# A change to a kernel

A Trainium2 kernel in raw Bass. Each change is traced through the code before it is run; then its result is given, and at the end why.

## The inputs

The reference program's inputs, by name, type and shape:

~~~text
L0_attn_inputs: float32 [1, 2048, 1024]
L0_attn_conv_w: float32 [3, 1024, 768]
L0_attn_conv_b: float32 [768]
L0_attn_wq: float32 [256, 16, 64]
L0_attn_bq: float32 [16, 64]
L0_attn_wk: float32 [256, 16, 64]
L0_attn_bk: float32 [16, 64]
L0_attn_wv: float32 [256, 16, 64]
L0_attn_bv: float32 [16, 64]
L0_attn_wo: float32 [16, 64, 256]
L0_attn_bo: float32 [256]
L0_attn_proj_w: float32 [256, 1024]
L0_attn_proj_b: float32 [1024]
L0_ffn_weight: float32 [1024, 1024]
L0_ffn_bias: float32 [1024]
L0_ffn_gate_w: float32 [8, 1024]
L0_ffn_in_channel_scale: float32 [8, 1024]
L0_ffn_out_channel_scale: float32 [8, 1024]
~~~

## The kernel

This version passes the check below. Parts that the changes do not touch are left out, as marked.

~~~python
from collections import namedtuple
from contextlib import ExitStack
import concourse.bass as bass
from concourse import mybir
F32 = mybir.dt.float32
F32R = mybir.dt.float32r
ALU = mybir.AluOpType
ACT = mybir.ActivationFunctionType
AX = mybir.AxisListType
P = 128
T = 2048
D = 1024
KD = D // P
# ... lines 14 to 18 left out
TAPS = 3
# ... lines 20 to 26 left out
HALF = 512
FTOK = 256
FT = FTOK // P
NG = T // FTOK
# ... lines 31 to 41 left out
def late(g):
    return isinstance(g, int) and g == NG - 1
def exists(g):
    return not isinstance(g, int) or 0 <= g < NG
SET_UP = ("first_loaded", "gate_loaded", "bias_loaded", "scales_loaded", "rows_zeroed", "adder_scales", "bias_halved", "w_signed")
# ... lines 47 to 52 left out
TensorSteps = namedtuple("TensorSteps", "transposes logits logits_back routing in_scale normed body")
def feed_forward(nc, sems, set_up, turn, src, dst, w_t, bias, gate_t, ics, ocs, ident, X, conv, sb, banks):
    tag = f"f{turn + 1}"
    def sem(name):
        return sems.enter_context(nc.semaphore(f"{tag}_{name}"))
    first_loaded, gate_loaded, bias_loaded, scales_loaded, rows_zeroed, adder_scales, bias_halved, w_signed = set_up
# ... lines 59 to 66 left out
    s_full, scaled, hi_done, lo_done = sem("s_full"), sem("scaled"), sem("hi_done"), sem("lo_done")
    o_full, o_copied = sem("o_full"), sem("o_copied")
    m_full, m_scaled = sem("m_full"), sem("m_scaled")
    res_loaded = [sem(f"res_loaded{t}") for t in range(FT)]
    res_biased, y_done = sem("res_biased"), sem("y_done")
# ... lines 72 to 90 stand in the diff
    logT = sb("logT", [P, FTOK])
    four_to_one = sb("four_to_one", [P, E])
    rt4 = sb("rt4", [P, FT, P])
    rT = sb("rT", [P, 2, FTOK], F32R)
# ... lines 95 to 103 left out
    if X is not None:
# ... lines 105 to 115 left out
    Xp = None if X is None else X[:].rearrange("p k (s m) -> p k s m", s=4)
    p_t, p_n, p_r, p_o, p_s, p_m = banks
# ... lines 118 to 121 left out
    def sync(sp):
# ... lines 123 to 129 left out
        def load_gate():
            sp.wait_ge(rows_zeroed, 1 + 2 * turn)
            sp.dma_start(gateT[:, 0:KD * E].rearrange("p (k e) -> p k e", e=E),
                         gate_t.rearrange("(k p) e -> p k e", p=P)).then_inc(gate_loaded, 16)
# ... lines 134 to 138 left out
        def load_w(s):
            sp.dma_start(w_raw[:, 2 * s:2 * s + 2, :], wv[s]).then_inc(w_loaded[s], 16)
        def load_bias():
            sp.dma_start(hbias[:], bias.partition_broadcast(P)).then_inc(bias_loaded, 16)
# ... lines 143 to 149 left out
        def body(g, p):
            if X is not None and late(g):
                sp.wait_ge(t_full, 4 * NG)
# ... lines 153 to 162 left out
        def stored():
            for count in y_stored:
                sp.wait_ge(count, 16 * (NG // 2) + 1)
        return SyncSteps(load_x, load_tiles, load_gate, load_scales, load_w, load_bias, load_res, store, stored, body)
    def pool(pool):
# ... lines 168 to 174 left out
        def zero_routing():
            pool.memset(rt4[:], 0.0).then_inc(consts, 1)
            if X is not None:
                pool.memset(Xp[:, :, :, 0:1], 0.0).then_inc(consts, 1)
                pool.memset(Xp[:, :, :, ROW - 1:ROW], 0.0).then_inc(consts, 1)
        def halve_bias():
            pool.wait_ge(bias_loaded, 16 + 16 * turn)
            pool.tensor_scalar(hbias[:], hbias[:], 0.5, None, ALU.mult).then_inc(bias_halved, 1)
# ... lines 183 to 186 left out
            pool.wait_ge(ln_var, g + 1)
            pool.tensor_tensor(rstd[:], vpe[:], minus_half[:], ALU.pow).then_inc(ln_rstd, 1)
        def differences(g):
# ... lines 190 to 196 stand in the diff
            if exists(g + 3):
                power(g + 3)
            if X is not None and exists(g - 1):
                pool.wait_ge(n_var, g)
                pool.tensor_tensor(nrstd[:], nvpe[:], minus_half[:], ALU.pow).then_inc(n_rstd, 1)
            for q in range(4):
                t, h = q // 2, slice(q % 2 * HALF, q % 2 * HALF + HALF)
                pool.wait_ge(res_loaded[t], 16 * g + 16)
                pool.tensor_tensor(res[:, t, h], res[:, t, h], hbias[:, h], ALU.add).then_inc(res_biased, 1)
                pool.wait_ge(res_biased, 4 * g + q + 1)
                pool.wait_ge(m_scaled, 4 * g + q + 1)
                pool.tensor_tensor(y[:, p, t, h], y[:, p, t, h], res[:, t, h], ALU.add).then_inc(y_done, 1)
                if q == 3 and X is not None and exists(g - 1) and not late(g):
                    differences(g - 1)
                if q == 0 and X is not None and late(g):
                    conv.outer_sum(pool, 0)
                    conv.outer_sum(pool, 1)
                if q >= 2 and X is not None and late(g):
                    t = q - 2
                    pool.wait_ge(n_var, NG + t)
                    pool.tensor_tensor(nrstd[:, t:t + 1], nvpe[:, t:t + 1], minus_half[:, t:t + 1], ALU.pow).then_inc(n_rstd, 1)
        return PoolSteps(zero_gate, zero_scales, set_half, zero_routing, power, halve_bias, body)
    def vector(dve):
# ... lines 220 to 223 left out
        def constants():
            dve.tensor_reduce(four_to_one[:], ident[:].rearrange("p (q r) -> p r q", q=4)[:, 0:E, :], AX.X, ALU.add).then_inc(adder_scales, 1)
# ... lines 226 to 240 left out
        def mean_var(g):
# ... lines 242 to 248 left out
            dve.tensor_scalar(vpe[:], mv[:, :, 1], EPS, None, ALU.add).then_inc(ln_var, 1)
# ... lines 250 to 273 left out
        def softmax(g):
# ... lines 275 to 277 left out
            dve.tensor_reduce(r_max[:], log, AX.X, ALU.max).then_inc(sm_step, 1)
            dve.wait_ge(sm_step, 6 * g + 1)
            dve.tensor_tensor(r_exp[:], log, r_max[:].unsqueeze(2).broadcast_to([P, FT, E]),
                              ALU.subtract).then_inc(sm_step, 1)
            dve.wait_ge(sm_exp, g + 1)
            dve.tensor_reduce(r_sum[:], r_exp[:], AX.X, ALU.add).then_inc(sm_step, 1)
# ... lines 284 to 286 left out
            dve.tensor_tensor(r_exp[:], r_exp[:], r_max[:].unsqueeze(2).broadcast_to([P, FT, E]),
                              ALU.mult).then_inc(sm_step, 1)
# ... lines 289 to 296 left out
        def scale(g, p, k):
            bank = scale_bank(g, k)
            dve.wait_ge(s_full, 8 * g + k + 1)
            dve.tensor_tensor(bank[:, FTOK:HALF], xT[p][:, k, :], bank[:, 0:FTOK], ALU.mult).then_inc(scaled, 1)
        def low(g, p, k):
            dve.wait_ge(hi_done, 8 * g + k + 1)
            wait(dve, m_full, 4 * g - 4)
            dve.tensor_tensor(a_lo[p][:, k, :], scale_bank(g, k)[:, FTOK:HALF], a_hi[p][:, k, :].bitcast(F32),
                              ALU.subtract).then_inc(lo_done, 1)
        def out_stats(g, p):
# ... lines 307 to 319 left out
            dve.tensor_scalar(nvpe[:], nmv[:, :, 1], EPS, None, ALU.add).then_inc(n_var, 1)
# ... lines 321 to 327 left out
        def last_stats(t):
            g, p = NG - 1, (NG - 1) % 2
            dve.wait_ge(y_done, 4 * g + 2 * t + 2)
            dve.wait_ge(y_normed, NG + t)
# ... lines 332 to 334 left out
            dve.wait_ge(n_stats, NG + t)
            dve.memset(wait_cell[:], 0.0)
            dve.bn_aggr(nmv[:, t, :], nst6[:, t]).then_inc(n_mean, 1)
            dve.wait_ge(n_mean, NG + t)
            dve.wait_ge(n_rstd, NG + t)
            dve.tensor_scalar(nvpe[:, t:t + 1], nmv[:, t, 1:2], EPS, None, ALU.add).then_inc(n_var, 1)
        def last_normalise(t):
            dve.wait_ge(n_rstd, NG + t + 1)
            dve.tensor_scalar(res[:, t, :], y[:, (NG - 1) % 2, t, :], nmv[:, t, 0:1], nrstd[:, t:t + 1],
                              ALU.subtract, ALU.mult).then_inc(y_normed, 1)
        def differences(copied, first, count):
            quads = slice(first + 1, first + 1 + count)
            dve.wait_ge(n_copied, copied + 1)
            for to, of in ((2, 0), (3, 1)):
                dve.tensor_tensor(Xp[:, :, to, quads], Xp[:, :, to, quads], Xp[:, :, of, quads], ALU.subtract)
        def body(g, p):
            for q in range(4):
                if q == 0 and X is not None and exists(g - 1):
# ... lines 353 to 363 left out
                if q == 2 and X is not None and exists(g - 1):
                    out_normalise(g - 1, 1 - p)
                if q == 3 and exists(g + 1):
# ... lines 367 to 376 stand in the diff
                dve.wait_ge(m_full, 4 * g + q + 1)
                dve.wait_ge(o_copied, 4 * g + q + 1)
                if q == 0:
                    if X is not None:
                        wait(dve, n_full, 4 * g - 3)
                    else:
                        wait(dve, y_stored[p], 8 * (g - p) + 1)
                dve.tensor_tensor(y[:, p, q // 2, q % 2 * HALF:q % 2 * HALF + HALF], p_m[:, q % 2, :],
                                  oscale[:, q % 2, :], ALU.mult).then_inc(m_scaled, 1)
        return VectorSteps(start, constants, tile_stats, mean_var, stats, normalise_tile, normalise, round_scales, part_scales,
                           softmax, scale, low, None if X is None else last_stats, None if X is None else last_normalise,
                           None if X is None else differences, body)
    def scalar(act):
        def copy_t(g, p, q):
            act.wait_ge(t_full, 4 * g + q + 1)
            wait(act, scaled, 8 * g - 16 + 2 * q + 2)
            bank = p_n if early(g) and q % 2 else p_t
            act.copy(xT[p][:, 2 * q:2 * q + 2, :], bank[:].rearrange("p (k t) -> p k t", k=2)).then_inc(t_copied, 1)
        def copy_logits(g):
            act.wait_ge(l_full, g + 1)
            act.copy(logT[:], p_r[:, 0:FTOK]).then_inc(l_copied, 1)
# ... lines 398 to 400 left out
        def copy_routing(g, p):
            act.wait_ge(r_full, g + 1)
            act.copy(rT[:, p, :], p_r[:, 0:FTOK]).then_inc(r_copied, 1)
        def high(g, p, k):
            act.wait_ge(scaled, 8 * g + k + 1)
            wait(act, m_full, 4 * g - 4)
            act.copy(a_hi[p][:, k, :], scale_bank(g, k)[:, FTOK:HALF]).then_inc(hi_done, 1)
# ... lines 408 to 410 left out
        def copy_normed(g, c):
            act.wait_ge(n_full, 4 * g + c + 2)
            k0 = c % 2 * 4
            bank = p_t if late(g) and c % 2 else p_n
            quads = bass.ds(g * (FTOK // 4) + (c // 2 * 32 + 1), 32)
            act.copy(Xp[:, k0:k0 + 4, :, quads], bank[:].rearrange("p (k s m) -> p k s m", k=4, s=4)).then_inc(n_copied, 1)
        def body(g, p):
            for q in range(4):
                act.wait_ge(o_full, 4 * g + q + 1)
                wait(act, m_scaled, 4 * g + q - 1)
                act.mul(oscale[:, q % 2, :], p_o[:], 0.5).then_inc(o_copied, 1)
# ... lines 422 to 446 left out
    def tensor(pe):
# ... lines 448 to 509 left out
        def normed(g, p, c):
            pe.wait_ge(y_normed, g + 2 + (late(g) and c // 2))
            wait(pe, n_copied, 4 * g + c + 1 - (late(g) and c > 0))
            if late(g):
                pe.wait_ge(t_copied, 4 * NG)
            bank = p_t if late(g) and c % 2 else p_n
            for j in range(4):
                k = c % 2 * 4 + j
                normalised = res[:, c // 2, :] if late(g) else y[:, p, c // 2, :]
                planes = bank[:, j * P:j * P + P].rearrange("p (s m) -> p m s", s=4)
                last = pe.transpose(planes, normalised[:, k * P:k * P + P], ident[:].rearrange("p (m s) -> p m s", s=4))
            last.then_inc(n_full, 1)
        def body(g, p):
            for q in range(4):
# ... lines 524 to 537 left out
                if q == 3 and X is not None and exists(g - 1):
                    for c in range(4):
                        normed(g - 1, 1 - p, c)
# ... lines 541 to 545 left out
                else:
# ... lines 547 to 553 left out
                        logits_back(g + 2)
                    if not first:
                        product(g, p, q, 4, KD)
                if q and exists(g + 3):
# ... lines 558 to 564 stand in the diff
                return nc.alloc_sbuf_tensor_at("f1_w_raw", shape, dt, offset=conv.at)
# ... lines 566 to 572 stand in the diff
            def _(sp):
                f = first.sync(sp)
                f.load_tiles()
                f.load_x(1, 1)
# ... lines 577 to 582 left out
                f.load_w(2)
                f.load_w(3)
                for t in range(FT):
# ... lines 586 to 591 stand in the diff
            def _(pool):
                f = first.pool(pool)
                f.zero_gate()
# ... lines 595 to 602 left out
            @block.vector
            def _(dve):
# ... lines 605 to 614 left out
                for k in range(KD):
                    f.scale(0, 0, k)
                    if k:
                        f.low(0, 0, k - 1)
                f.low(0, 0, KD - 1)
                f.normalise(2, 0)
# ... lines 621 to 628 stand in the diff
            @block.scalar
            def _(act):
                f = first.scalar(act)
# ... lines 632 to 642 left out
                for k in range(KD):
                    f.high(0, 0, k)
                f.copy_logits(1)
                for k in range(4, KD):
# ... lines 647 to 651 left out
                for c in range(4):
                    f.copy_normed(NG - 1, c)
            @block.tensor
            def _(pe):
# ... lines 656 to 665 left out
                    f.in_scale(0, 0, k)
                f.logits(1, 1)
                for k in range(2, KD):
# ... lines 669 to 676 stand in the diff
STAGES = 3
RING = 3
# ... lines 679 to 684 stand in the diff
    def __init__(self, nc, sems, at, conv_w):
        def sem(name):
            return sems.enter_context(nc.semaphore(f"c_{name}"))
        def sb(name, shape, dt=F32, offset=None):
            size = 4
            for n in shape[1:]:
                size *= n
            if offset is None:
                offset = self.end
                self.end += -(-size // 32) * 32
            return nc.alloc_sbuf_tensor_at(f"c_{name}", shape, dt, offset=offset)
        self.at = self.end = at
# ... lines 697 to 713 stand in the diff
    def first_split_high(self, act, c):
        act.wait_ge(self.chunk_used, 16 * (UNITS_C - 1) + c // KQ * 8 + c % KQ + 1)
        act.wait_ge(self.first_taken, 2 * NCH + c + 1)
# ... lines 717 to 719 left out
    def first_split_low(self, dve, c):
        high, low = (x[:, c, :].rearrange("p (t s m) -> p t s m", t=GT, s=4) for x in self.xs)
        tokens = by_tile(self.Y[:, c, :, 0:GTOK // 4])
        dve.wait_ge(self.xs_hi, c + 1)
# ... lines 724 to 729 stand in the diff
            sp.wait_ge(self.filter_ready, 2 * (n - 2) + 2)
        elif n >= 2 * NCH + 2:
            sp.wait_ge(self.sum_made, 2 * (n - 2 - 2 * NCH) + 2)
        taps = slice(0, TAPS, 1 if j < 2 else 2)
        sp.dma_start(self.raw[:, h, taps, :], self.conv_w[c, h, :, taps, :]).then_inc(self.raw_loaded[h], 16)
    def outer_scale(self, act, n):
        h = n % 2
        act.wait_ge(self.raw_loaded[h], 16 * (n // 2) + 16)
        act.mul(self.raw[:, h, 2, :], self.raw[:, h, 2, :], 4.0).then_inc(self.outer_scaled, 1)
    def outer_sum(self, pool, n):
# ... lines 740 to 742 left out
        else:
            pool.wait_ge(self.raw_loaded[h], 16 * (n // 2) + 16)
        pool.tensor_tensor(self.raw[:, h, 0, :], self.raw[:, h, 0, :], self.raw[:, h, 2, :], ALU.add).then_inc(self.outer_made, 1)
# ... lines 746 to 761 stand in the diff
    w_loaded, w_hi, w_lo = sem("w_loaded"), sem("w_hi"), sem("w_lo")
    raw_loaded, outer_made, sum_made = conv.raw_loaded, conv.outer_made, conv.sum_made
    filter_high, filter_ready, chunk_used = conv.filter_high, conv.filter_ready, conv.chunk_used
# ... lines 765 to 771 stand in the diff
        Xp = X[:].rearrange("p k (s m) -> p k s m", s=4)
        def plane(k, s, first=1):
            return Xp[:, k, s, first:first + QUADS4]
        def refill(r):
            return 4 * (r // 8) + r % 4, r // 4 % 2
# ... lines 777 to 787 stand in the diff
                    sp.wait_ge(y_final, c + 1)
                    sp.wait_ge(first_taken, 2 * NCH + c + 1)
                    sp.wait_ge(y_added, 5 * c + 5)
                    sp.dma_start(Yd[c], Y[:, c].rearrange("p s m -> p (s m)")).then_inc(y_stored, 16)
            for c in range(NCH - 2, NCH):
# ... lines 793 to 795 left out
                sp.dma_start(Yd[c], Y[:, c].rearrange("p s m -> p (s m)")).then_inc(y_stored, 16)
        @block.gpsimd
        def _(pool):
            def shift(k):
                wait(pool, plane_step, 7 * k - 5)
                pool.tensor_tensor(room[:, 0], plane(k, 3, 0), plane(k, 1, 0), ALU.add).then_inc(shifted, 1)
                wait(pool, plane_step, 7 * k - 3)
                pool.tensor_tensor(room[:, 1], plane(k, 0, 2), plane(k, 0), ALU.subtract).then_inc(shifted, 1)
            for k in range(KD):
                conv.outer_sum(pool, k + 2)
                shift(k)
            for n in range(KD + 2, 2 * NCH):
# ... lines 808 to 810 left out
        @block.scalar
        def _(act):
            def high(n, f):
                i, h = 2 * n + f, n % 2
                if n < 4 * NCH:
                    act.wait_ge(sum_made, i - 4 * NCH + 1)
                    source = p_u[:, 2 * h + f, :]
# ... lines 818 to 824 stand in the diff
                act.copy(vh[:, 0, k, :], plane(k, 0)).then_inc(data_hi, 1)
                act.copy(vh[:, 1, k, :], plane(k, 3)).then_inc(data_hi, 1)
            def third_high(r):
                k, f = refill(r)
                act.wait_ge(chunk_used, 16 * (2 * NCH - 1) + r + 1)
                act.copy(vh[:, f, k, :], plane(k, 1 + f)).then_inc(data_hi, 1)
            def take(n):
                j, c = n // NCH, n % NCH
                act.wait_ge(chunk_used, 16 * n + 16)
                if j == 0:
                    wait(act, first_taken, n)
                    act.mul(room[:, 2], p_m[:, n % 2, 1, :], 1.0 / 24).then_inc(second_taken, 1)
# ... lines 837 to 840 left out
                if j == 1:
# ... lines 842 to 845 left out
                    act.activation(room[:, 1], p_m[:, n % 2, 1, :], ACT.Identity, bias=ncb[:, c:c + 1], scale=-1.0 / 6).then_inc(second_taken, 1)
# ... lines 847 to 883 left out
            for n in range(4 * NCH + 2, PAIRS):
                for f in range(2):
                    high(n, f)
                if n % 2 and n >= 4 * NCH + 5:
                    m = (n - 4 * NCH - 5) // 2
                    act.wait_ge(w_loaded, 16 * len(w_parts))
# ... lines 890 to 902 stand in the diff
                dve.scalar_tensor_tensor(p_u[:, 1, :], room[:, 0], 4.0, w, ALU.mult, ALU.add).then_inc(plane_step, 1)
                dve.scalar_tensor_tensor(p0, p0, -3.0, r, ALU.mult, ALU.add).then_inc(plane_step, 1)
                dve.scalar_tensor_tensor(r, r, -5.0, room[:, 1], ALU.mult, ALU.add).then_inc(plane_step, 1)
                dve.wait_ge(plane_step, done + 2)
                dve.scalar_tensor_tensor(p1, p1, -4.0, p_u[:, 1, :], ALU.mult, ALU.add).then_inc(plane_step, 1)
                dve.wait_ge(plane_step, done + 3)
                dve.tensor_tensor(w, p_u[:, 0, :], p0, ALU.subtract).then_inc(plane_step, 1)
                dve.tensor_tensor(p0, p_u[:, 0, :], p0, ALU.add).then_inc(plane_step, 1)
            def sums(n):
                h = n % 2
                dve.wait_ge(outer_made, n + 1)
                if n < 2 * NCH + 2:
                    dve.wait_ge(plane_step, 7 * KD)
                else:
                    dve.wait_ge(filter_ready, 2 * n - 2)
                dve.tensor_tensor(p_u[:, 2 * h, :], raw[:, h, 0, :], raw[:, h, 1, :], ALU.add).then_inc(sum_made, 1)
                dve.tensor_tensor(p_u[:, 2 * h + 1, :], raw[:, h, 0, :], raw[:, h, 1, :], ALU.subtract).then_inc(sum_made, 1)
            def finish(n, f):
                i, h = 2 * n + f, n % 2
                if n < 2 * NCH:
                    conv.first_filter(dve, n, f)
                else:
                    dve.wait_ge(filter_high, i - 4 * NCH + 1)
                    source = p_u[:, 2 * h + f, :] if n < 4 * NCH else raw[:, h, 2 * f, :]
                    dve.tensor_tensor(ring[:, i % RING, 1, :], source, ring[:, i % RING, 0, :].bitcast(F32),
                                      ALU.subtract).then_inc(filter_ready, 1)
            def second_low(r):
                k, f = refill(r)
                dve.wait_ge(data_hi, 2 * k + f + 1)
                dve.wait_ge(chunk_used, 16 * (NCH - 1) + r + 1)
                dve.tensor_tensor(vl[:, f, k, :], plane(k, 3 * f), vh[:, f, k, :].bitcast(F32), ALU.subtract).then_inc(data_ready, 1)
            def third_low(r):
                k, f = refill(r)
                dve.wait_ge(data_hi, 16 + r + 1)
                dve.tensor_tensor(vl[:, f, k, :], plane(k, 1 + f), vh[:, f, k, :].bitcast(F32), ALU.subtract).then_inc(data_ready, 1)
            def add(n):
                j, c = n // NCH, n % NCH
                first, second = p_m[:, n % 2, 0, :], p_m[:, n % 2, 1, :]
                if j == 0:
                    dve.wait_ge(second_taken, n + 1)
                    dve.scalar_tensor_tensor(Y[:, c, 0], first, 1.0 / 24, room[:, 2], ALU.mult, ALU.add)
                    dve.scalar_tensor_tensor(Y[:, c, 3], first, 1.0 / 24, room[:, 2], ALU.mult, ALU.subtract).then_inc(first_taken, 1)
                if j == 1:
                    dve.wait_ge(second_taken, n + 1)
                    dve.scalar_tensor_tensor(second, first, -1.0 / 6, room[:, 1], ALU.mult, ALU.subtract).then_inc(y_added, 1)
                    dve.scalar_tensor_tensor(first, first, -1.0 / 6, room[:, 0], ALU.mult, ALU.add).then_inc(y_added, 1)
                    dve.wait_ge(y_scaled, c + 1)
                    dve.wait_ge(y_added, 5 * c + 1)
                    dve.tensor_tensor(Y[:, c, 1], second, Y[:, c, 1], ALU.add).then_inc(y_added, 1)
                    dve.tensor_tensor(Y[:, c, 3], second, Y[:, c, 3], ALU.add).then_inc(y_added, 1)
                    dve.wait_ge(y_added, 5 * c + 2)
                    dve.tensor_tensor(Y[:, c, 0], first, Y[:, c, 0], ALU.add).then_inc(y_added, 1)
                    dve.tensor_tensor(Y[:, c, 2], first, Y[:, c, 2], ALU.add).then_inc(first_taken, 1)
                if j == 2:
                    dve.wait_ge(chunk_used, 16 * n + 16)
                    dve.wait_ge(y_added, 5 * c + 5)
# ... lines 959 to 966 stand in the diff
                    add((n - 3) // 2)
                finish(n, 1)
                if n - 2 < KD:
# ... lines 970 to 973 left out
            for n in range(2 * NCH, 4 * NCH):
# ... lines 975 to 977 left out
                finish(n, 0)
# ... lines 979 to 981 left out
                if n % 2:
                    add((n - 3) // 2)
                finish(n, 1)
# ... lines 985 to 990 left out
            for n in range(4 * NCH, PAIRS):
# ... lines 992 to 1001 left out
                if n % 2 and n >= 4 * NCH + 5:
# ... lines 1003 to 1005 left out
                    dve.tensor_tensor(low, whole, high.bitcast(F32), ALU.subtract).then_inc(w_lo, 1)
# ... lines 1007 to 1010 left out
        @block.tensor
        def _(pe):
# ... lines 1013 to 1023 left out
            def product(n, h, f, q):
                j, c = n // NCH, n % NCH
                i, k = 4 * n + 2 * h + f, KQ * h + q
                slot, cols = i % RING, slice(q * P, q * P + P)
                start, stop = h == 0 and q == 0, h == 1 and q == KQ - 1
# ... lines 1029 to 1038 stand in the diff
                    last = pe.matmul(out, ring[:, slot, 1, cols], vh[:, f, k, :], start=False, stop=stop)
                last.then_inc(chunk_used, 1)
            for n in range(UNITS_C):
                for h in range(2):
                    if n == 0:
                        for q in range(KQ):
                            for f in range(2):
                                product(n, h, f, q)
                    else:
                        for f in range(2):
                            if h == 0:
                                bank_taken(n, f)
                            for q in range(KQ):
# ... lines 1052 to 1068 left out
    after = [("wo", 0, m) for m in range(WC)]
    if not last:
        for n, part in enumerate((0, 2, 1, 3)):
            rounds[14 + n].append(("qk", 1, part))
        after = [("v", 1, n) for n in range(2 * GT)] + after
# ... lines 1074 to 1079 left out
    rounds, after = general(first, last)
# ... lines 1081 to 1085 left out
SECOND_FROM_CONV = dict(xT0=0, ics_hi=12288, rt4=16384, ocs_hi=20480, rT=24576, logT=26624, xT1=32768, ocs3=61440, ocs_raw=61440, a_hi0=65536, ics3=73728, ics_raw=73728,
                        a_lo0=77824, res=112640, oscale=120832, hbias=124928, a_hi1=129024, a_lo1=137216)
SECOND_SMALL = 94368
def attention_phase(nc, block, sems, conv, Yd, x1, x2, x_room, x_at, wp, bq, bk, bv, bo, bp, ident, second_phase):
    def sem(name):
        return sems.enter_context(nc.semaphore(f"a_{name}"))
# ... lines 1092 to 1106 left out
    with ExitStack() as ctx:
        def sb(name, shape, offset, dt=F32):
            return nc.alloc_sbuf_tensor_at(f"a_{name}", shape, dt, offset=conv.at + offset)
        def ps(name, shape):
            return ctx.enter_context(nc.psum_tensor(f"a_{name}", shape, F32))
        hi, lo = {}, {}
        for n, name in enumerate(WEIGHTS):
            for part, w in enumerate((hi, lo)):
                w[name] = x_room[:, 2 * n + part, 0:WC * HE].rearrange("p (c n) -> p c n", c=KH if name == "wo" else WC)
# ... lines 1116 to 1119 left out
        bps = sb("bps", [P, D], 28672)
# ... lines 1121 to 1124 left out
        residual = sb("residual", [P, 2, D], 86016)
# ... lines 1126 to 1128 left out
        wp_raw = sb("wp_raw", [P, WC, D], 96256)
        lo["wp"] = sb("wp_lo", [P, WC, D], 96256, F32R)
        hi["wp"] = sb("wp_hi", [P, WC, D], 104448, F32R)
        oT = [sb("oT_hi", [P, KH, GTOK], 112640, F32R), sb("oT_lo", [P, KH, GTOK], 129024, F32R)]
        small = conv.end - conv.at
        bqs, bks, bvs, bos = (sb(n, [P, w], small + 32 * i) for i, (n, w) in enumerate((("bqs", KH), ("bks", KH), ("bvs", KH), ("bos", WC))))
        mask = sb("mask", [P, P], small + 128)
        order = conv.room[:, 2, 0:P]
        p_s, p_t, p_g = ps("p_s", [P, 2, HALF]), ps("p_t", [P, 2, HALF]), ps("p_g", [P, 2, HALF])
        p_o = ps("p_o", [P, 2, HALF])
        small_at = [conv.at + SECOND_SMALL]
        def second_sb(name, shape, dt=F32):
            if name in SECOND_AT:
                offset = x_at + SECOND_AT[name]
# ... lines 1143 to 1151 left out
        second = second_phase(second_sb, (p_s[:, 0, :], p_s[:, 1, :], p_t[:, 0, :], p_t[:, 1, :], p_o, p_g))
        Yp = Yd.rearrange("c p (s m) -> c p s m", s=4)
# ... lines 1154 to 1167 left out
        def _(sp):
# ... lines 1169 to 1172 left out
            def load_x(g, t):
                n, room, before = place(g, t)
                if n < 2:
                    sp.wait_ge(x_stored[n], 64 * before + 1)
                for s, rows in enumerate(plane_rows):
                    sp.dma_start(room[rows, :], x1v[g, t, s]).then_inc(x_loaded[n], 16)
            def store_x(g, t):
                n, room, before = place(g, t)
                sp.wait_ge(x_summed[n], 2 * before + 2)
                for s, rows in enumerate(plane_rows):
                    sp.dma_start(x2v[g, t, s], room[rows, :]).then_inc(x_stored[n], 16)
            for to, of in ((bqs, bq), (bks, bk), (bvs, bv), (bos, bo)):
                sp.dma_start(to[:], of).then_inc(bias_loaded, 16)
# ... lines 1186 to 1188 left out
            sp.wait_ge(conv.chunk_used, 16 * UNITS_C)
# ... lines 1190 to 1229 left out
            sp.wait_ge(gen_full, number(AG - 1, False, True, ("wo", 0, WC - 1)) + 1)
# ... lines 1231 to 1243 left out
        def _(pool):
            s2 = second.pool(pool)
            pool.wait_ge(conv.first_taken, NCH)
            for a in range(4):
                rows = slice(32 * a, 32 * a + 32)
                wait(pool, mask_made, 3 * a)
                pool.memset(order[:], 0.0).then_inc(mask_made, 1)
# ... lines 1251 to 1255 left out
                pool.tensor_copy(mask[rows, :], order[rows, :]).then_inc(mask_made, 1)
            pool.wait_ge(proj_loaded, 2 * 16)
            def add_bias(g, t):
                n, room, before = place(g, t)
                pool.wait_ge(x_loaded[n], 64 * before + 64)
                pool.tensor_tensor(room, room, bps[:], ALU.add).then_inc(x_biased[n], 1)
            def body(g, first, last):
# ... lines 1263 to 1269 left out
                for u in range(UNITS):
                    pool.wait_ge(sum_inverted, UNITS * g + u + 1)
                    r = u % SLOTS
                    pool.tensor_tensor(s[:, r], s[:, r], sums[:, r].unsqueeze(2).broadcast_to([P, 4, P]),
                                       ALU.mult).then_inc(probs_ready, 1)
# ... lines 1275 to 1291 left out
        def _(act):
# ... lines 1293 to 1296 left out
            def take(g, count, bank, step):
                what, offset, i = step
                p = p_g[:, bank, :]
                if what == "qk" and i % 2 == 0:
# ... lines 1301 to 1303 left out
                    act.activation(q[:, c // 2 % 2, c % 2, :], p, ACT.Identity, bias=bqs[:, c:c + 1]).then_inc(q_ready, 1)
                if what == "v":
                    act.wait_ge(gen_full, count)
                    wait(act, pv_done, UNITS * (g + offset))
                    act.copy(v[:, i // 2, i % 2 * HALF:i % 2 * HALF + HALF], p).then_inc(v_ready, 1)
                if what == "wo":
                    act.wait_ge(gen_full, count)
                    act.activation(oo[0][:, i, :], p, ACT.Identity, bias=bos[:, i:i + 1]).then_inc(oo_hi, 1)
# ... lines 1312 to 1320 left out
            def body(g, first, last):
                rounds, after = general(first, last)
                for u in range(ROUNDS):
# ... lines 1324 to 1349 left out
                    if u >= V_LAG + 3 and (u - V_LAG - 3) % 4 == 0:
# ... lines 1351 to 1354 left out
                        for i in range(2):
                            act.activation(oT[0][:, 2 * quad + i, :], p_o[:, i, :], ACT.Identity,
                                           bias=bvs[:, 2 * quad + i:2 * quad + i + 1]).then_inc(o_hi, 1)
# ... lines 1358 to 1384 left out
        def _(dve):
# ... lines 1386 to 1394 left out
            def take(g, count, bank, step):
                what, offset, i = step
                p = p_g[:, bank, :]
                if what == "qk" and i % 2 == 1:
# ... lines 1399 to 1401 left out
                    dve.tensor_scalar(kk[:, c // 2 % 2, c % 2, :], p, bks[:, c:c + 1], None, ALU.add).then_inc(k_ready, 1)
                if what == "wo":
                    dve.wait_ge(oo_hi, WC * (g + offset) + i + 1)
                    dve.scalar_tensor_tensor(oo[1][:, i, :], p, bos[:, i:i + 1], oo[0][:, i, :].bitcast(F32),
                                             ALU.add, ALU.subtract).then_inc(oo_lo, 1)
                if what == "proj":
                    n, room, before = place(g + offset, i // 2)
                    dve.wait_ge(gen_full, count)
                    dve.wait_ge(x_biased[n], before + 1)
                    cols = room[:, i % 2 * HALF:i % 2 * HALF + HALF]
                    dve.tensor_tensor(cols, p, cols, ALU.add).then_inc(x_summed[n], 1)
# ... lines 1413 to 1417 left out
            def body(g, first, last):
                rounds, after = general(first, last)
                for u in range(ROUNDS):
                    if u < UNITS:
# ... lines 1422 to 1424 left out
                        dve.tensor_tensor(s[:, r], p_s[:, u % 2, :].rearrange("p (h t) -> p h t", h=4),
                                          mask[:].unsqueeze(1).broadcast_to([P, 4, P]), ALU.add).then_inc(s_masked, 1)
                        dve.wait_ge(s_masked, n + 1)
                        dve.tensor_reduce(sums[:, r], s[:, r], AX.X, ALU.max).then_inc(s_max, 1)
                        dve.wait_ge(s_max, n + 1)
                        dve.tensor_scalar(nmx[:, r], sums[:, r], -SCALE, None, ALU.mult).then_inc(s_bias, 1)
# ... lines 1431 to 1437 left out
                    if T_LAG <= u < UNITS + T_LAG:
# ... lines 1439 to 1441 left out
                        dve.tensor_copy(pt[:, w % SLOTS].rearrange("p h t -> p (h t)"), p_t[:, w % 2, :]).then_inc(pt_copied, 1)
# ... lines 1443 to 1457 left out
                    if u >= V_LAG + 3 and (u - V_LAG - 3) % 4 == 0:
                        quad = (u - V_LAG - 3) // 4
                        for i in range(2):
                            c = 2 * quad + i
                            dve.wait_ge(o_hi, KH * g + c + 1)
                            dve.scalar_tensor_tensor(oT[1][:, c, :], p_o[:, i, :], bvs[:, c:c + 1], oT[0][:, c, :].bitcast(F32),
                                                     ALU.add, ALU.subtract).then_inc(o_lo, 1)
                if first:
                    dve.wait_ge(wp_hi, 1)
                    dve.tensor_tensor(lo["wp"][:], wp_raw[:], hi["wp"][:].bitcast(F32), ALU.subtract).then_inc(wp_lo, 1)
# ... lines 1468 to 1486 left out
        def _(pe):
# ... lines 1488 to 1500 left out
            def product(g, bank, step):
# ... lines 1502 to 1507 left out
                if what == "v":
                    pe.wait_ge(xs_lo, NCH * g + NCH)
                    tokens, cols = slice(i // 2 * P, i // 2 * P + P), slice(i % 2 * HALF, i % 2 * HALF + HALF)
# ... lines 1511 to 1514 left out
                if what == "proj":
                    pe.wait_ge(oo_lo, WC * g + WC)
                    tokens, cols = slice(i // 2 * P, i // 2 * P + P), slice(i % 2 * HALF, i % 2 * HALF + HALF)
# ... lines 1518 to 1606 left out
def macaron_kernel(nc, x, conv_w, conv_b, wq, bq, wk, bk, wv, bv, wo, bo, wp, bp, w_t, bias, gate_t, ics, ocs, out):
    x1 = nc.dram_tensor("x_after_ffn1", (T, D), F32).ap()
    x2 = nc.dram_tensor("x_after_attention", (T, D), F32).ap()
    conv_out = nc.dram_tensor("conv_out", (NCH, P, T), F32).ap()
    with ExitStack() as sems, ExitStack() as ctx:
        ident = ctx.enter_context(nc.sbuf_tensor("ident", [P, P], F32))
        zeroed = sems.enter_context(nc.semaphore("zeroed"))
        set_up = [sems.enter_context(nc.semaphore(f"f_{name}")) for name in SET_UP]
        with nc.Block() as block:
            @block.gpsimd
            def _(pool):
                pool.memset(ident[:], 0.0).then_inc(zeroed, 1)
                pool.wait_ge(zeroed, 1)
                pool.affine_select(out=ident[:], in_=ident[:], compare_op=ALU.not_equal, fill=1.0, base=0,
                                   pattern=[[-1, P]], channel_multiplier=1)
        x_at = nc.sbuf_base
# ... lines 1623 to 1633 stand in the diff
    import concourse.bacc as _bacc
    from concourse import mybir as _mybir
    from concourse.bass_utils import run_bass_kernel_spmd as _run
# ... lines 1637 to 1641 left out
    laid = {
        "x": a["attn_inputs"].reshape(T, D),
        "conv_w": a["attn_conv_w"].reshape(TAPS, 2, KQ, P, NCH, P).transpose(4, 1, 3, 0, 2, 5).reshape(NCH, 2, P, TAPS, KQ * P),
        "conv_b": columns(a["attn_conv_b"]),
        "wq": chunked(a["attn_wq"], WC), "bq": columns(a["attn_bq"]),
        "wk": chunked(a["attn_wk"], WC), "bk": columns(a["attn_bk"]),
        "wv": chunked(a["attn_wv"], WC), "bv": columns(a["attn_bv"]),
        "wo": chunked(a["attn_wo"].reshape(HE, W), KH), "bo": columns(a["attn_bo"]),
        "wp": chunked(a["attn_proj_w"], WC), "bp": a["attn_proj_b"],
        "w_t": a["ffn_weight"].T, "bias": a["ffn_bias"], "gate_t": a["ffn_gate_w"].T,
# ... lines 1652 to 1655 left out
    for name, value in laid.items():
        value = _np.ascontiguousarray(value)
        arrays[f"in_{name}_dram"] = value
        args.append(nc.dram_tensor(f"in_{name}_dram", value.shape, _mybir.dt.from_np(value.dtype), kind="ExternalInput").ap())
    args.append(nc.dram_tensor("out_0_dram", (T, D), _mybir.dt.float32, kind="ExternalOutput").ap())
# ... lines 1661 to 1663 left out
~~~

## The check

Each version is built for the chip and then run in the instruction-level simulator with its race detector on. The run must end, and the outputs must be finite and agree with the reference within bounds. A version can fail by a data race, a semaphore race, a deadlock, NaN or inf, wrong values, a read of memory that it has not written, or a refusal by the build. The simulator fills memory that was never written with NaN and refuses most reads of bytes that still belong to an earlier tile.

## Change 1, to the kernel above

~~~diff
--- before.py
+++ after.py
@@ -72,19 +72,21 @@
     y_stored = [sem(f"y_stored{p}") for p in range(2)]
     if X is not None:
         n_stats, n_mean, n_var, n_rstd, y_normed = (sem(n) for n in ("n_stats", "n_mean", "n_var", "n_rstd", "y_normed"))
-        n_full, n_copied = sem("n_full"), sem("n_copied")
+        n_full, n_copied, differenced = sem("n_full"), sem("n_copied"), sem("differenced")
     srcv = src.rearrange("(g t p) d -> g p t d", p=P, t=FT)
     dstv = dst.rearrange("(g t p) d -> g p t d", p=P, t=FT)
     wv = w_t.rearrange("(s k p) o -> s p k o", k=2, p=P)
     wsign, w_raw = sb("wsign", [P, KD, D], F32R), sb("w_raw", [P, KD, D])
-    a_hi = [sb(f"a_hi{p}", [P, KD, FTOK], F32R) for p in range(2)]
-    a_lo = [sb(f"a_lo{p}", [P, KD, FTOK], F32R) for p in range(2)]
+    a_hi = [sb("a_hi0", [P, KD, FTOK], F32R)]
+    a_lo = [sb("a_lo0", [P, KD, FTOK], F32R)]
     xT = [sb(f"xT{p}", [P, KD, FTOK]) for p in range(2)]
     xin = sb("xin", [P, 2, FT, D])
+    ics3 = sb("ics3", [P, D], F32R)
+    a_hi.append(sb("a_hi1", [P, KD, FTOK], F32R))
+    a_lo.append(sb("a_lo1", [P, KD, FTOK], F32R))
     y = sb("y", [P, 2, FT, D])
     res = sb("res", [P, FT, D])
     oscale = sb("oscale", [P, 2, HALF])
-    ics3 = sb("ics3", [P, D], F32R)
     ocs3 = sb("ocs3", [P, D], F32R)
     hbias = sb("hbias", [P, D])
     gateT = sb("gateT", [P, (KD - 1) * E + QROWS])
@@ -190,7 +192,8 @@
             quads = bass.ds(g * (FTOK // 4) + 1, FTOK // 4)
             pool.wait_ge(n_copied, 4 * g + 5)
             for to, of in ((2, 0), (3, 1)):
-                pool.tensor_tensor(Xp[:, :, to, quads], Xp[:, :, to, quads], Xp[:, :, of, quads], ALU.subtract)
+                last = pool.tensor_tensor(Xp[:, :, to, quads], Xp[:, :, to, quads], Xp[:, :, of, quads], ALU.subtract)
+            last.then_inc(differenced, 1)
         def body(g, p):
             if first_round(g):
                 pool.wait_ge(bias_halved, 1 + turn)
@@ -367,10 +370,15 @@
                     low(g + 1, 1 - p, KD - 1)
                 if q == 3 and exists(g + 4):
                     stats(g + 4, p)
-                if q == 2 and X is not None and late(g):
-                    dve.wait_ge(scaled, 8 * NG)
-                    for i in range(RING):
-                        conv.first_filter(dve, i // 2, i % 2)
+                if q == 1 and X is not None and late(g):
+                    dve.wait_ge(differenced, NG - 2)
+                    conv.first_data(dve, Xp, 0, 0)
+                    conv.first_data(dve, Xp, 1, 0)
+                if q in (1, 2) and X is not None and late(g):
+                    for f in range(2):
+                        conv.first_filter(dve, q - 1, f)
+                if q in (2, 3) and X is not None and late(g):
+                    conv.first_data(dve, Xp, q, 0)
                 if q == 3 and X is not None and late(g):
                     last_stats(0)
                     last_normalise(0)
@@ -558,7 +566,7 @@
                     transposes(g + 3, 1 - p, (0, 1, 3)[q - 1])
         return TensorSteps(transposes, logits, logits_back, routing, in_scale, normed, body)
     return Phase(sync, pool, vector, scalar, tensor)
-def first_phase(nc, sems, set_up, x, x1, w_t, bias, gate_t, ics, ocs, ident, X, conv):
+def first_phase(nc, sems, set_up, x, x1, w_t, bias, gate_t, ics, ocs, ident, X, conv, conv_banks):
     with ExitStack() as ctx:
         def sb(name, shape, dt=F32):
             if name == "w_raw":
@@ -566,7 +574,9 @@
             return ctx.enter_context(nc.sbuf_tensor(f"f1_{name}", shape, dt))
         def ps(name, shape):
             return ctx.enter_context(nc.psum_tensor(f"f1_{name}", shape, F32))
-        banks = tuple(ps(name, [P, HALF]) for name in ("p_t", "p_n", "p_r", "p_o")) + (ps("p_s", [P, 2, HALF]), ps("p_m", [P, 2, HALF]))
+        p_s = conv_banks[:, 0]
+        banks = (ps("p_t", [P, HALF]), ps("p_n", [P, HALF]), conv_banks[:, 1, 0, :], conv_banks[:, 1, 1, :], p_s, ps("p_m", [P, 2, HALF]))
+        Xp = X[:].rearrange("p k (s m) -> p k s m", s=4)
         first = feed_forward(nc, sems, set_up, 0, x, x1, w_t, bias, gate_t, ics, ocs, ident, X, conv, sb, banks)
         with nc.Block() as block:
             @block.sync
@@ -586,6 +596,8 @@
                     f.load_res(0, t)
                 f.load_x(3, 1)
                 group_loop(sp, f.body)
+                conv.load(sp, 2)
+                conv.load(sp, 3)
                 f.store(NG - 1, (NG - 1) % 2)
                 f.stored()
             @block.gpsimd
@@ -621,8 +633,12 @@
                 f.softmax(1)
                 f.stats(3, 1)
                 group_loop(dve, f.body)
+                conv.first_data(dve, Xp, 4, 0)
                 f.last_stats(1)
+                conv.first_data(dve, Xp, 5, 0)
                 f.last_normalise(1)
+                conv.first_data(dve, Xp, 6, 0)
+                conv.first_data(dve, Xp, 7, 0)
                 f.differences(4 * (NG - 1), (NG - 2) * (FTOK // 4), FTOK // 4)
                 for t in range(FT):
                     f.differences(4 * (NG - 1) + 2 * t + 2, (NG - 1) * (FTOK // 4) + t * (P // 4), P // 4)
@@ -669,8 +685,12 @@
                     f.in_scale(0, 0, k)
                 f.logits_back(1)
                 group_loop(pe, f.body)
-                for c in range(4):
-                    f.normed(NG - 1, (NG - 1) % 2, c)
+                for k in range(KD):
+                    for n in range(2):
+                        conv.first_product(pe, p_s[:, n, 0:EARLY], k, n)
+                    if k in (0, 4):
+                        f.normed(NG - 1, (NG - 1) % 2, k // 2)
+                        f.normed(NG - 1, (NG - 1) % 2, k // 2 + 1)
 QUADS4 = T // 4
 ROW = QUADS4 + 2
 KQ = KD // 2
@@ -679,6 +699,7 @@
 PAIRS = STAGES * NCH * 2
 ENTRIES = 2 * PAIRS
 UNITS_C = STAGES * NCH
+EARLY = (NG - 2) * (FTOK // 4)
 def by_tile(planes):
     return planes.rearrange("p s (t m) -> p t s m", t=GT)
 class Convolution:
@@ -697,17 +718,17 @@
         self.vh = sb("vh", [P, 2, KD, QUADS4], F32R)
         self.vf = sb("vf", [P, 2, KD, QUADS4], F32, self.end)
         self.vl = sb("vl", [P, 2, KD, QUADS4], F32R)
+        self.raw = sb("raw", [P, 2, TAPS, KQ * P])
         self.ring_f = sb("ring_f", [P, RING, 2, KQ * P], F32, self.end)
         self.ring = sb("ring", [P, RING, 2, KQ * P], F32R)
         self.room = sb("room", [P, 3, QUADS4])
-        self.raw = sb("raw", [P, 2, TAPS, KQ * P])
         self.Y = sb("Y", [P, NCH, 4, QUADS4])
         self.cb, self.ncb = sb("cb", [P, NCH]), sb("ncb", [P, NCH])
         self.conv_w = conv_w
         self.raw_loaded = [sem(f"raw_loaded{h}") for h in range(2)]
         self.outer_scaled, self.outer_made, self.sum_made = sem("outer_scaled"), sem("outer_made"), sem("sum_made")
         self.filter_high, self.filter_ready = sem("filter_high"), sem("filter_ready")
-        self.chunk_used = sem("chunk_used")
+        self.chunk_used, self.data_ready = sem("chunk_used"), sem("data_ready")
         self.first_taken, self.y_final, self.y_stored = sem("first_taken"), sem("y_final"), sem("y_stored")
         self.xs = [sb("xs_hi", [P, NCH, GTOK], F32R, at), sb("xs_lo", [P, NCH, GTOK], F32R, at + 4 * 2 * KD * QUADS4)]
         self.xs_hi, self.xs_lo = sem("xs_hi"), sem("xs_lo")
@@ -724,6 +745,23 @@
         dve.tensor_tensor(low, tokens, high.bitcast(F32), ALU.subtract).then_inc(self.xs_lo, 1)
     def used(self, i):
         return 8 * (i // 2 + 1) if i < 4 else 4 * (i + 1)
+    def half(self, i):
+        slot, part = ((0, 0), (1, 0), (0, 1), (1, 1), (2, 0), (2, 1))[i % (2 * RING)]
+        return self.ring_f[:, slot, part, :]
+    def slot_free(self, i):
+        last = 2 * PAIRS // STAGES
+        return self.used(last - (4, 3, 1)[i - last] if i < last + RING else i - RING)
+    def first_data(self, dve, Xp, k, part):
+        cols = slice(EARLY, QUADS4) if part else slice(0, EARLY)
+        quads = slice(cols.start + 1, cols.stop + 1)
+        for f in range(2):
+            dve.scalar_tensor_tensor(self.vf[:, f, k, cols], Xp[:, k, 2, quads], -2.0 if f else 2.0, Xp[:, k, 3, quads],
+                                     ALU.mult, ALU.add).then_inc(self.data_ready, 1)
+    def first_product(self, pe, out, k, f):
+        i, q = k // KQ * 2 + f, k % KQ
+        pe.wait_ge(self.filter_ready, i + 1)
+        pe.wait_ge(self.data_ready, 2 * k + f + 1)
+        pe.matmul(out, self.half(i)[:, q * P:q * P + P], self.vf[:, f, k, 0:EARLY], start=k == 0, stop=k == KD - 1)
     def load(self, sp, n):
         j, c, h = n // (2 * NCH), n // 2 % NCH, n % 2
         if 2 <= n < 2 * NCH + 2 or n >= 4 * NCH + 2:
@@ -746,16 +784,16 @@
     def first_filter(self, dve, n, f):
         i, h = 2 * n + f, n % 2
         dve.wait_ge(self.outer_made, n + 1)
-        if i >= RING:
-            dve.wait_ge(self.chunk_used, self.used(i - RING))
-        dve.scalar_tensor_tensor(self.ring_f[:, i % RING, 0, :], self.raw[:, h, 1, :], -2.0 if f else 2.0, self.raw[:, h, 0, :],
+        if i >= 2 * RING:
+            dve.wait_ge(self.chunk_used, self.used(i - 2 * RING))
+        dve.scalar_tensor_tensor(self.half(i), self.raw[:, h, 1, :], -2.0 if f else 2.0, self.raw[:, h, 0, :],
                                  ALU.mult, ALU.add).then_inc(self.filter_ready, 1)
-def conv_phase(nc, block, sems, conv, conv_b, Yd, X, attention_weights, x_room):
+def conv_phase(nc, block, sems, conv, conv_b, Yd, X, attention_weights, x_room, p_m):
     def sem(name):
         return sems.enter_context(nc.semaphore(f"c_{name}"))
     bias_loaded, bias_negated = sem("bias_loaded"), sem("bias_negated")
     shifted, plane_step = sem("shifted"), sem("plane_step")
-    data_hi, data_ready = sem("data_hi"), sem("data_ready")
+    data_hi, data_ready = sem("data_hi"), conv.data_ready
     second_taken = sem("second_taken")
     y_scaled, y_added = sem("y_scaled"), sem("y_added")
     first_taken, y_final, y_stored = conv.first_taken, conv.y_final, conv.y_stored
@@ -765,7 +803,6 @@
     vh, vf, vl, ring_f, ring, room, raw, Y = conv.vh, conv.vf, conv.vl, conv.ring_f, conv.ring, conv.room, conv.raw, conv.Y
     cb, ncb, used = conv.cb, conv.ncb, conv.used
     with ExitStack() as ctx:
-        p_m = ctx.enter_context(nc.psum_tensor("c_p_m", [P, 2, 2, QUADS4], F32))
         p_u = ctx.enter_context(nc.psum_tensor("c_p_u", [P, 4, QUADS4], F32))
         w_parts = [(X[:, 2 * n + 1, 0:w.shape[1]], x_room[:, 2 * n, 0:w.shape[1]], x_room[:, 2 * n + 1, 0:w.shape[1]])
                    for n, w in enumerate(attention_weights)]
@@ -777,11 +814,11 @@
         @block.sync
         def _(sp):
             sp.dma_start(cb[:], conv_b).then_inc(bias_loaded, 16)
-            for n in range(2, PAIRS):
+            for n in range(4, PAIRS):
                 conv.load(sp, n)
                 if n == 4 * NCH + 3:
                     for m, w in enumerate(attention_weights):
-                        sp.wait_ge(data_ready, 32 + (6, 8, 14, 16)[m])
+                        sp.wait_ge(data_ready, 48 + (6, 8, 14, 16)[m])
                         sp.dma_start(w_parts[m][0], w).then_inc(w_loaded, 16)
                 c = (n - 4 * NCH - 4) // 2
                 if n >= 4 * NCH + 4 and n % 2 == 0:
@@ -818,7 +855,7 @@
                 else:
                     act.wait_ge(raw_loaded[h], 16 * (n // 2) + 16)
                     source = raw[:, h, 2 * f, :]
-                act.wait_ge(chunk_used, used(i - RING))
+                act.wait_ge(chunk_used, conv.slot_free(i))
                 act.copy(ring[:, i % RING, 0, :], source).then_inc(filter_high, 1)
             def second_high(k):
                 act.wait_ge(plane_step, 7 * k + 7)
@@ -890,13 +927,10 @@
                     act.copy(w_parts[m][1], w_parts[m][0]).then_inc(w_hi, 1)
         @block.vector
         def _(dve):
-            def first_data(k):
-                w, r = plane(k, 3), plane(k, 2)
-                dve.scalar_tensor_tensor(vf[:, 0, k, :], r, 2.0, w, ALU.mult, ALU.add).then_inc(data_ready, 1)
-                dve.scalar_tensor_tensor(vf[:, 1, k, :], r, -2.0, w, ALU.mult, ALU.add).then_inc(data_ready, 1)
             def planes(k):
                 done = 7 * k
                 p0, p1, r, w = (plane(k, s) for s in range(4))
+                dve.wait_ge(data_ready, 16 + 2 * k + 2)
                 dve.wait_ge(shifted, 2 * k + 2)
                 wait(dve, plane_step, done)
                 dve.scalar_tensor_tensor(p_u[:, 0, :], p1, -3.0, w, ALU.mult, ALU.add).then_inc(plane_step, 1)
@@ -959,8 +993,7 @@
                     dve.scalar_tensor_tensor(Y[:, c, 0], first, 0.25, Y[:, c, 0], ALU.mult, ALU.add).then_inc(first_taken, 1)
                     dve.tensor_tensor(Y[:, c, 3], second, Y[:, c, 3], ALU.add).then_inc(y_final, 1)
             for k in range(KD):
-                first_data(k)
-            finish(1, 1)
+                conv.first_data(dve, Xp, k, 1)
             for n in range(2, 2 * NCH):
                 finish(n, 0)
                 if n % 2 and n >= 3:
@@ -1029,10 +1062,11 @@
                 if q == 0:
                     pe.wait_ge(filter_ready, i + 1)
                 if c == 0:
-                    pe.wait_ge(data_ready, 16 * j + (2 * k + f if j == 0 else 8 * h + 4 * f + q) + 1)
+                    pe.wait_ge(data_ready, 16 * (j + 1) + (2 * k + f if j == 0 else 8 * h + 4 * f + q) + 1)
                 out = p_m[:, n % 2, f, :]
                 if j == 0:
-                    last = pe.matmul(out, ring_f[:, slot, 0, cols], vf[:, f, k, :], start=start, stop=stop)
+                    quads = slice(0 if c else EARLY, QUADS4)
+                    last = pe.matmul(out[:, quads], conv.half(i)[:, cols], vf[:, f, k, quads], start=start, stop=stop)
                 else:
                     pe.matmul(out, ring[:, slot, 0, cols], vh[:, f, k, :], start=start, stop=False)
                     pe.matmul(out, ring[:, slot, 0, cols], vl[:, f, k, :], start=False, stop=False)
@@ -1623,11 +1657,14 @@
         with nc.sbuf_tensor("X", [P, KD, 4 * ROW], F32) as X:
             x_room = nc.alloc_sbuf_tensor_at("x_room", [P, KD, 4 * ROW], F32R, offset=x_at)
             conv = Convolution(nc, sems, nc.sbuf_base, conv_w)
-            first_phase(nc, sems, set_up, x, x1, w_t, bias, gate_t, ics, ocs, ident, X, conv)
+            shared = ExitStack()
+            conv_banks = shared.enter_context(nc.psum_tensor("c_p_m", [P, 2, 2, QUADS4], F32))
+            first_phase(nc, sems, set_up, x, x1, w_t, bias, gate_t, ics, ocs, ident, X, conv, conv_banks)
             def second_phase(sb, banks):
                 return feed_forward(nc, sems, set_up, 1, x2, out, w_t, bias, gate_t, ics, ocs, ident, None, None, sb, banks)
             with nc.Block() as block:
-                conv_phase(nc, block, sems, conv, conv_b, conv_out, X, (wq, wk, wv, wo), x_room)
+                conv_phase(nc, block, sems, conv, conv_b, conv_out, X, (wq, wk, wv, wo), x_room, conv_banks)
+                shared.close()
                 attention_phase(nc, block, sems, conv, conv_out, x1, x2, x_room, x_at, wp, bq, bk, bv, bo, bp, ident, second_phase)
 def kernel(**inputs):
     import numpy as _np
~~~

### Trace

1. Hunks in order.
- Feed-forward: new semaphore `differenced`; SBUF order becomes `wsign, a_hi0, a_lo0, xT0, xT1, xin, ics3, a_hi1, a_lo1, y, ...`.
- Pool `differences`: its second op increments `differenced`.
- DVE late body: `first_data` k=0..3 and four `first_filter` calls, instead of three filters at q=2.
- `first_phase`: p_s, p_r, p_o become views of `conv_banks`. SP gains `conv.load` 2 and 3; DVE gains `first_data` 4..7; PE interleaves `first_product` with `normed`.
- Convolution: `raw` moves before the ring; `half`, `slot_free`, `first_data` and `first_product` are new; `data_ready` moves to the class.
- `conv_phase`: `p_m` is passed in, loads start at 4, `data_ready` constants grow by 16, DVE does part 1, and unit 0 covers only quads 384..511.
- `macaron_kernel`: `shared` holds the four banks.

2. Which bytes coincide? Offsets run from `conv.at`, where the first phase's tensors also start. `wsign` is 0..32768, a_hi0 to 40960, a_lo0 to 49152, xT0 to 57344, xT1 to 65536, xin to 81920, ics3 to 86016, a_hi1 to 94208. Convolution: vh 0..32768, vf/vl to 65536, raw to 77824, ring to 90112, room to 96256, then Y. So vf f=0 lies on a_hi0/a_lo0, f=1 on xT0/xT1; raw on xin; ring slot 0 on xin's p=1, t=1 rows; slot 1 on ics3; slot 2 on a_hi1.

3. Does an early filter hit a live buffer? The late group is g=7, p=1, so a_hi1 is live. `half(0..3)` gives (0,0), (1,0), (0,1), (1,1), all in slots 0 and 1. Slot 0: `outer_made` follows the raw loads, and SP waits `t_full, 4 * NG`. Slot 1: DVE's scale of group 7 waited `s_full` up to 64, so PE has finished with ics3. Slot 2 is first written by i=4 in the next Block.

4. Does vf hit live data? At late q=1 DVE has passed q=0's `dve.wait_ge(m_full, 4 * g + q + 1)`, which is 29. PE matmuls complete in program order, so group 6's reads of a_hi0 and a_lo0 are over. xT0 belonged to group 6. xT1 was last read by DVE's scale of group 7, before this body.

5. Are X's planes ready for `first_data`? `EARLY` is 6*64 = 384, the quads of groups 0..5. Pool runs `differences(g - 1)` for g=1..6, six increments, and DVE waits `differenced, NG - 2` = 6. Only the second subtract increments. The Trainium skill's GPSIMD page says each core works through its own partitions and completion needs all eight, so every core has finished the first one too. Both ops use the same partitions. Group 6's quads, 384 upward, are differenced by DVE later and read only by part 1 after the Block.

6. Can the late group lock? DVE q=1 waits `outer_made` 1. Pool's late q=0 needs `m_scaled` 29, which DVE's q=0 gave, then calls both `outer_sum`s. These may depend on ScalarE's `outer_scale`, whose place is in left-out lines. At that point ScalarE can go through its q=2, since q=2 waits m_scaled 29; only q=3 would block. Not settled by printed lines, since the filters were formerly reached one q later.
After the loop PE at k=0 needs filter_ready 2 and data_ready 2, both from q=1. `normed` 0 and 1 need y_normed 9, from q=3. k=4 needs data_ready 10, given straight after DVE's loop. `normed` 2 and 3 need y_normed 10, which DVE reaches without a new PE result. k=5..7 follow. SP's load 3 waits filter_ready 4, from q=2. No printed cycle.

7. PSUM. conv_banks takes four banks, p_t and p_n two, p_m two: eight. The conv phase has four plus p_u's four. `shared.close()` precedes the attention's eight. `first_product` writes `conv_banks[:, 0, n, 0:384]`, the same place as `p_m[:, 0, f, :]`. Group 7's p_s readers are finished: DVE `low` waited on `hi_done`, and filter_ready comes later. In the conv phase a `start` matmul on quads 384..511 clears the bank's bits; the PSUM page says bits only, never data, and the first 384 columns are already full sums.

8. Counts. Early data gives 16, part 1 reaches 32. Unit 0 waits 16+2k+f+1; second stage 32+, third 48+; the weight loads use 48+. `planes(k)` waits 16+2k+2. All agree.

9. Is `(4, 3, 1)` in `slot_free` right? NCH must be known. `small = conv.end - conv.at` must clear oT_lo, at 129024. wp_hi spans 104448..112640, so WC=2; `v`'s two halves of 512 give HE=1024 and KH=8. oT_hi spans 16384 bytes, so oT_lo would end at 145408, which is 96256 + 6*8192. NCH=6 fits exactly. Then last = 2*36//3 = 24, a multiple of 6. Slot 0 last holds entries 18 and 20, slot 1 holds 19 and 21, slot 2 holds 22 and 23. The waits are used(20), used(21) and used(23): right for both parts, and for DVE's write through `filter_high`.

10. The six-half ring in the first stage: i=6 reuses half 0 and waits used(0)=8, the end of unit 0's h=0. i=4 and 5 are fresh. i=23 waits used(17)=72, behind nothing that needs i=23. raw load 4 waits filter_ready 6, given by pair 2. Loads 2 and 3 wait filter_ready 2 and 4, so raw is not overwritten early, and raw_loaded keeps its totals.

11. The attention phase uses fixed offsets while room and ring have moved. residual (86016..94208) now lies on ring slot 2 and room[0..1]; its loads belong to SP, which waits `conv.chunk_used, 16 * UNITS_C` before its later work. Room's j=1 readers precede that count through the bank waits.
`order = conv.room[:, 2, 0:P]` moves to 94208..94720, and SECOND_SMALL starts at 94368. Pool writes `order` after `first_taken, NCH`, when room[2] is free. Could a small second-phase tensor be written before Pool copies `order` into mask? Pool's own set-up follows in its queue, and the gate load waits `rows_zeroed`. Where DVE calls `constants()` is in left-out lines, so this is open rather than a finding.

12. Operands: `first_data` and `first_filter` are SBUF DVE ops; PE reads F32 SBUF with at most 512 output columns. The views support the slicing shown.

13. Weighing: no printed line yields a fault. The riskiest new access is vf over a_hi0, closed by the `m_full` wait of 29. Remaining doubts are the place of `outer_scale` and the moved `order` cell. A pass is the likelier forecast, with a race next.

Verdict before the run: it passes the check (chance of passing: 66 in 100).

### Result

The version failed with a data race.

~~~text
RaceCondition: Single-core race (core 0)
WRITE(a_start_cells_5128) without proper synchronization with prior op READ(c_room_76) which is Pool instruction #152, but this WRITE is only synchronized with Pool instructions through #149.
Prior Instruction I-5559 :  PL TensorCopy wait:S[a_mask_made]>=2 out=[dt.float32@a_mask_5138_set:[[128, 32], [1, 128]]] in=[dt.float32@c_room_76_set+1024:[[1536, 32], [1, 128]]]  update:S[a_mask_made]++1
Current Instruction I-6970 : DVE Memset out=[dt.float32@a_start_cells_5128_set:[[2, 128], [1, 1]]] mode=Const constant=0  update:S[a_x_stored0]++1
~~~

## Trying a fix

Step 11 named the moved `order` cell and left it open; that is this fault. `a_start_cells_5128` is attention's own tensor. DVE's memset I-6970 knows Pool only through #149, while #152, I-5559, still reads `c_room_76` at element 1024. A repair must order all four row copies before DVE leaves the convolution.

~~~diff
--- before.py
+++ after.py
@@ -730,4 +730,5 @@
         self.filter_high, self.filter_ready = sem("filter_high"), sem("filter_ready")
         self.chunk_used, self.data_ready = sem("chunk_used"), sem("data_ready")
+        self.order_free = sem("order_free")
         self.first_taken, self.y_final, self.y_stored = sem("first_taken"), sem("y_final"), sem("y_stored")
         self.xs = [sb("xs_hi", [P, NCH, GTOK], F32R, at), sb("xs_lo", [P, NCH, GTOK], F32R, at + 4 * 2 * KD * QUADS4)]
@@ -989,4 +990,5 @@
                     dve.tensor_tensor(Y[:, c, 2], first, Y[:, c, 2], ALU.add).then_inc(first_taken, 1)
                 if j == 2:
+                    dve.wait_ge(conv.order_free, 1)
                     dve.wait_ge(chunk_used, 16 * n + 16)
                     dve.wait_ge(y_added, 5 * c + 5)
@@ -1168,5 +1170,5 @@
         bqs, bks, bvs, bos = (sb(n, [P, w], small + 32 * i) for i, (n, w) in enumerate((("bqs", KH), ("bks", KH), ("bvs", KH), ("bos", WC))))
         mask = sb("mask", [P, P], small + 128)
-        order = conv.room[:, 2, 0:P]
+        order, self_order_free = conv.room[:, 2, 0:P], conv.order_free
         p_s, p_t, p_g = ps("p_s", [P, 2, HALF]), ps("p_t", [P, 2, HALF]), ps("p_g", [P, 2, HALF])
         p_o = ps("p_o", [P, 2, HALF])
@@ -1289,4 +1291,6 @@
                 pool.wait_ge(mask_made, 3 * a + 2)
                 pool.tensor_copy(mask[rows, :], order[rows, :]).then_inc(mask_made, 1)
+            pool.wait_ge(mask_made, 12)
+            pool.memset(order[:], 0.0).then_inc(self_order_free, 1)
             pool.wait_ge(proj_loaded, 2 * 16)
             def add_bias(g, t):
~~~

The last memset of `order` follows `mask_made` 12, and every third-stage `add` waits for it. DVE's later memset is then ordered, and so is whatever waits for `first_taken` above 2 * NCH. Pool needs only `first_taken` NCH before the mask, from DVE's first-stage adds, so no cycle appears. One semaphore is added and no SBUF. The risks are a hidden increment of `mask_made`, a left-out early write elsewhere over `order`, and another moved buffer that this race hid. Chance of passing: 74 in 100.

The patched version passed the check.

The pass confirms the missing order. The patched version, not run on a chip, cures the race but over-orders: DVE's third-stage `add` waits for the mask and an extra memset, though it does not touch `order`. The cause's "must" is false: a wait in front of DVE's memset for all four row copies, or moving `order` to bytes free at that time, would also remove this race. "Pool needs only `first_taken` NCH" also misses the `conv.outer_sum(pool, k + 2)` calls queued before it.

## Why change 1 failed

The rule comes from the message: a write must be ordered after an earlier read of the same bytes on another engine. The lines that place `a_start_cells` are left out, so the message is what shows that its bytes meet those of `order`. Before the change `order` ended 11936 bytes below `SECOND_SMALL`, and 94208..94720 lay inside the old `raw`. The Trainium skill's architecture page says engines run in parallel and calls unsynchronised access a real hazard, so a chip is exposed too.

The trace in hindsight. Step 11 reached the place and stopped. It leaned on "Pool's own set-up follows in its queue", which says nothing about DVE, and filed the rest as "open rather than a finding".

A 352-byte overlap above `SECOND_SMALL` (94368..94720) that the old layout did not have needed a line ordering every writer of those bytes against `mask_made`. None is printed. `gateT` has no entry in `SECOND_FROM_CONV`, and SP writes it in `load_gate()`, so a small tensor written by another engine was already a candidate (`SECOND_AT` is not printed). The step also asked only about second-phase tensors: the other 160 bytes of `order`, 94208..94368, lie just past `residual`, where left-out lines can place the attention's own cells. The gate load's `rows_zeroed` wait is SP's and does nothing for DVE.

Step 13 then named vf over a_hi0 as the riskiest access and gave the overlap only as a remaining doubt, with a pass ahead of it. The layout sums in steps 2 and 9 recount correctly; NCH = 6 there rests on an exact fit, not on a printed constant.

To carry over. When a change reorders an allocator's tensors, recompute every alias into them against the fixed offsets left unchanged. Treat a new overlap as unsafe until the accesses on both sides are shown to be ordered.
